# A change to a kernel

A Trainium2 kernel in raw Bass. Each change is traced through the code before it is run; then its result is given, and at the end why.

## The kernel

This version passes the check below. Parts that the changes do not touch are left out, as marked.

~~~python
from contextlib import ExitStack
import concourse.bass as bass
from concourse import mybir
ALU = mybir.AluOpType
ACT = mybir.ActivationFunctionType
F32 = mybir.dt.float32
BF16 = mybir.dt.bfloat16
I32 = mybir.dt.int32
AX_X = mybir.AxisListType.X
ds = bass.ds
P = 128
UNROLL = 4
BY_DMA = (2, 1)
BY_PE = tuple(UNROLL - n for n in BY_DMA)
SUM_BANKS = 2
RUN = 5
def build_gnn(nc, x, src, dst, edge_type, edge_weight, rel, msg_w, msg_b, upd_w, upd_b, gate_w, gate_b, out):
    N, C = x.shape
    H = C // 2
    E = src.shape[0]
    R = rel.shape[0]
    NB = -(-N // P)
    NBX = NB + 1
    LAST = N - (NB - 1) * P
    ER = max(d for d in range(1, P + 1) if E % d == 0)
    EC = E // ER
    T = -(-((E + NB * (P - 1)) // P) // (2 * UNROLL)) * 2 * UNROLL
    G = T // UNROLL
    PAIRS = G // 2
    RT = max(d for d in range(1, P + 1) if R % d == 0)
    RK = R // RT
    W0 = H + 2
    W1 = C + 2
    SPAN = RUN * P
    assert -(-(E + NB * (SPAN - 1)) // SPAN) <= G and E + SPAN <= T * P
    STEPS = -(-E // SPAN)
    FAR = float(2 * NBX * P)
    DST_ACT = NB - NB // 2
    SRC_ACT = NB // 2 + 1
    EPS = 1e-5
    B4 = 4
    CB = C // B4
    BN = max(d for d in range(1, 2 * UNROLL) if NB % d == 0)
    BATCHES = NB // BN
    BN_C = BN * C
    PIECES = [(0, UNROLL), (UNROLL, BN)]
    assert UNROLL < BN <= 7 and BATCHES % 2 and BATCHES > 3
    NCUM = NBX + 3
    FB = 5
    assert EC % FB == 0 and C == 2 * P
    rec_dram = nc.dram_tensor("edge_records", [E + P, 4], F32).ap()
    row_dram = nc.dram_tensor("rows_by_source", [T * P, W0], F32).ap()
    h_dram = nc.dram_tensor("scaled_nodes", [NB * P, W1], F32).ap()
    r_dram = nc.dram_tensor("gated_relations", [R, W1], F32).ap()
    x_halves = x.rearrange("n (h c) -> (n h) c", h=2)
    with ExitStack() as ctx:
        def sb(name, shape, dt):
            return ctx.enter_context(nc.sbuf_tensor(name, shape, dt))
        def sem(name):
            return ctx.enter_context(nc.semaphore(name))
        bank = [ctx.enter_context(nc.psum_tensor(f"bank{k}", [P, 512], F32)) for k in range(8)]
# ... lines 62 to 133 left out
        gate = sb("gate", [P, RK], F32)
        bias_col = sb("bias_col", [P, 2], F32)
        ring = sb("ring", [P, 2 * UNROLL * W1 * 2], F32)
        hg = [ring[:, q * UNROLL * W1:(q + 1) * UNROLL * W1] for q in range(2)]
        rg = [ring[:, (2 + q) * UNROLL * W1:(3 + q) * UNROLL * W1] for q in range(2)]
        xg = [ring[:, q * UNROLL * H:(q + 1) * UNROLL * H] for q in range(2)]
        xs = [ring[:, (2 * H + q * W0) * UNROLL:(2 * H + (q + 1) * W0) * UNROLL] for q in range(2)]
        RING_USED = 2 * (H + W0) * UNROLL
        out_rows = [ring[:, RING_USED + q * UNROLL * W0:RING_USED + (q + 1) * UNROLL * W0] for q in range(2)]
        run_rows = [ring[:, RING_USED + q * RUN * W0:RING_USED + (q + 1) * RUN * W0] for q in range(2)]
        RING_USED += 2 * RUN * W0
        gate_wb, bias_raw = (ring[:, RING_USED + k * C:RING_USED + (k + 1) * C] for k in range(2))
        run_base = ring[:, RING_USED + 2 * C:RING_USED + 2 * C + G]
        assert RING_USED + 2 * C + G <= 4 * UNROLL * W1
        onehot = [sb(f"onehot{q}", [P, UNROLL * P], BF16) for q in range(2)]
# ... lines 149 to 156 left out
        block_onehot = [sb(f"block_onehot{q}", [P, UNROLL * NBX], BF16) for q in range(2)]
        position = sb("position", [P, UNROLL], F32)
        ranked_sb = sb("ranked_sb", [P, UNROLL * NBX], F32)
        gather_idx = [sb(f"gather_idx{q}", [P, UNROLL], I32) for q in range(2)]
        type_idx = [sb(f"type_idx{q}", [P, UNROLL], I32) for q in range(2)]
        type_col = [sb(f"type_col{q}", [P, BY_PE[q]], F32) for q in range(2)]
        scatter_idx = [sb(f"scatter_idx{q}", [P, UNROLL], I32) for q in range(2)]
        type_onehot = [rg[q][0:RT, BY_DMA[q] * W1:BY_DMA[q] * W1 + RK * BY_PE[q] * P // 2].bitcast(BF16) for q in range(2)]
        assert RK * P // 2 <= W1
        types_bf = onehot[0]
        type_bank = bank[SUM_BANKS]
        row_bank = [[bank[SUM_BANKS + 1 + BY_PE[0] * q + t] for t in range(BY_PE[q])] for q in range(2)]
        product = [sb(f"product{q}", [P, UNROLL * W1], F32) for q in range(2)]
# ... lines 170 to 187 left out
        row_out_bank = [bank[2 + q] for q in range(2)]
# ... lines 189 to 219 left out
        ones_set = sem("ones_set")
# ... lines 221 to 254 left out
        position_ready = sem("position_ready")
        scatter_idx_ready = sem("scatter_idx_ready")
        onehot_turned_done = sem("onehot_turned_done")
        onehot_turned_copied = sem("onehot_turned_copied")
        rows_done = sem("rows_done")
        rows_ready = sem("rows_ready")
        rows_stored = [sem(f"rows_stored{q}") for q in range(2)]
        idx_ready = sem("idx_ready")
        weight0_ready = sem("weight0_ready")
        x_gathered = [sem(f"x_gathered{q}") for q in range(2)]
        x_scaled = sem("x_scaled")
        local0_ready = sem("local0_ready")
        onehot0_ready = sem("onehot0_ready")
# ... lines 268 to 321 left out
        out_stored = [sem(f"out_stored{q}") for q in range(2)]
        def blocks_of(ap, width, first, n):
            return ap.rearrange("(b p) c -> p b c", p=P)[:, ds(first, n), 0:width]
        def tiles(ap, n):
            return ap.rearrange("p (s c) -> p s c", s=n)
        def columns(engine, table, first, n, most):
            _, values = nc.values_load_multi_w_load_instructions(
                table[0:1, ds(first, n)], engines=(engine,), min_val=0, max_val=most,
                skip_runtime_bounds_check_because="the tables hold only what most allows")
            return values
        GATHERED = [16 * (UNROLL + BY_DMA[q]) for q in range(2)]
        block = ctx.enter_context(nc.Block())
        @block.sync
        def _(sp):
            def as_rows(a):
                return a.rearrange("(p c) -> p c", p=ER)
# ... lines 338 to 346 left out
            def blocks(w):
                return [[w[0], w[1], w[2], w[3]], [w[1], w[0], w[3], w[2]],
                        [w[2], w[3], w[0], w[1]], [w[3], w[2], w[1], w[0]]]
            for m, w in enumerate((msg_w, upd_w)):
                for o, line in enumerate(blocks(w)):
                    for c, piece in enumerate(line):
                        p0, c0 = (o % 2) * CB, (2 * m + o // 2) * C + c * CB
                        sp.dma_start(w_nat[p0:p0 + CB, c0:c0 + CB], piece).then_inc(weights_in, 16)
            sp.dma_start(tiles(rel_sb[0:RT, :], RK), rel.rearrange("(k p) c -> p k c", p=RT)).then_inc(weights_in, 16)
            sp.dma_start(gate_wb[:, :], gate_w.broadcast_to([P, C])).then_inc(weights_in, 16)
            sp.dma_start(gate_bb[:, :], gate_b.rearrange("(a b) -> a b", b=1).broadcast_to([P, 1])).then_inc(weights_in, 16)
# ... lines 358 to 370 left out
            sp.wait_ge(rel_ready, 1)
            sp.dma_start(r_dram.rearrange("(k p) c -> p k c", p=RT), tiles(rel_out[0:RT, :], RK)).then_inc(rel_stored, 16)
            def load_run(i, q):
                off = sp.value_load(run_offset[0:1, ds(i * 2 + q, 1)], min_val=0, max_val=E)
                sp.dma_start(run_rows[q], row_dram[ds(off, SPAN), :].rearrange("(p j) c -> p (j c)", j=RUN)
                             ).then_inc(run_in[q], 16)
            sp.wait_ge(run_tables_ready, 2)
            for q in range(2):
                sp.wait_ge(rows_stored[q], 16 * UNROLL * PAIRS)
            load_run(0, 0)
            load_run(0, 1)
            with sp.Fori(1, PAIRS) as i:
                for q in range(2):
                    sp.wait_ge(run_summed, i * 2 + (q + 1))
                    load_run(i, q)
            def store_h(g):
                for h, (first, end) in enumerate(PIECES):
                    sp.wait_ge(h_built, g * 2 + (h + 5))
                    sp.dma_start(blocks_of(h_dram, W1, g * BN + first, end - first),
                                 tiles(h_rows[h][:, 0:(end - first) * W1], end - first)).then_inc(h_stored[h], 16)
            with sp.Fori(0, BATCHES) as g:
                store_h(g)
            def store_out(g, q):
                sp.wait_ge(out_built, g + 1)
                sp.dma_start(blocks_of(out[0:(NB - 1) * P, :], C, g * BN, BN), tiles(y_out[q], BN)).then_inc(out_stored[q], 16)
            with sp.Fori(0, (BATCHES - 1) // 2) as i:
                for q in range(2):
# ... lines 398 to 400 left out
            sp.dma_start(blocks_of(out[0:(NB - 1) * P, :], C, NB - BN, BN - 1),
                         tiles(y_out[0][:, 0:(BN - 1) * C], BN - 1)).then_inc(out_stored[0], 16)
            sp.wait_ge(out_stored[0], 16 * ((BATCHES + 1) // 2 + 1))
            sp.wait_ge(out_stored[1], 16 * (BATCHES // 2))
        @block.gpsimd
        def _(pool):
# ... lines 407 to 451 left out
            pool.wait_ge(pad_stored, 16)
            pool.sem_inc(rec_ready, 1)
            pool.wait_ge(tables_ready, 3)
            pool.memset(src_sum, 0.0).then_inc(src_sum_zero, 1)
            pool.wait_ge(src_counted, 1)
            pool.memset(acc0[:, :], 0.0).then_inc(acc0_zero, 1)
            pool.wait_ge(ones_set, 4)
            def scatter_rows(n, q):
                pool.wait_ge(scatter_idx_ready, n)
                pool.wait_ge(key_ready, n)
                pool.wait_ge(rows_ready, n + 2)
                pool.sem_inc(wait_holder, 1)
                for s in range(UNROLL):
                    pool.indirect_dma_start(row_dram, bass.IndirectOffsetOnAxis(ap=scatter_idx[q][:, s:s + 1], axis=0),
                                            out_rows[q][:, s * W0:(s + 1) * W0], None).then_inc(rows_stored[q], 16)
            with pool.Fori(0, PAIRS) as i:
                for q in range(2):
                    scatter_rows(i * 2 + (q + 1), q)
            def gather_rows(n, q):
                pool.wait_ge(idx_ready, n)
                pool.wait_ge(x_scaled, n)
                pool.sem_inc(wait_holder, 1)
                for s in range(UNROLL):
                    pool.indirect_dma_start(xg[q][:, s * H:(s + 1) * H], None, x_halves,
                                            bass.IndirectOffsetOnAxis(ap=gather_idx[q][:, s:s + 1], axis=0)
                                            ).then_inc(x_gathered[q], 16)
# ... lines 478 to 484 left out
            pool.wait_ge(run_added, G + 2)
            pool.dma_start(tiles(rel_rest, RK), r_dram.rearrange("(k p) c -> p k c", p=RT)).then_inc(rel_loaded, 16)
            pool.wait_ge(rel_loaded, 16)
            for k in range(3):
# ... lines 489 to 510 left out
        def _(act):
# ... lines 512 to 522 left out
            def rec_col(i, q, f):
                return records[:, ds(i * (8 * UNROLL) + 4 * UNROLL * q, 4 * UNROLL)].rearrange(
                    "p (s f) -> p s f", f=4)[:, :, f]
            def indices0(i, q, peel=False):
                if not peel:
                    act.wait_ge(x_gathered[q], i * (16 * UNROLL))
                act.activation(gather_idx[q][:, :], rec_col(i, q, 1), ACT.Copy, scale=2.0, bias=1.0).then_inc(idx_ready, 1)
            def columns0(i, q):
                act.wait_ge(rec_in, i * (32 * UNROLL) + 32 * UNROLL)
                act.copy(src_int[q][:, :], rec_col(i, q, 1)).then_inc(src_int_ready, 1)
                act.wait_ge(rows_ready, i * 2 + (q + 1))
                act.copy(weight[q][:, :], rec_col(i, q, 2)).then_inc(weight_ready, 1)
            def copy_turned_onehot(n, q):
                act.wait_ge(onehot_turned_done, n)
                act.copy(onehot_turned[q][:, :], onehot_turned_bank[q]).then_inc(onehot_turned_copied, 1)
            def weigh_rows(i, q, peel=False):
                n = i * 2 + (q + 1)
                act.wait_ge(weight_ready, n)
                act.wait_ge(rows_done, n)
                if not peel:
                    act.wait_ge(rows_stored[q], i * (16 * UNROLL))
                for s in range(UNROLL):
                    scaled = act.mul(out_rows[q][:, s * W0:s * W0 + H], row_out_bank[q][:, s * P:s * P + H],
                                     weight[q][:, s:s + 1])
                scaled.then_inc(rows_ready, 1)
            def forward(i, q, peel=False, last=False):
                if not (last and q):
                    following = (i, 1) if q == 0 else (i + 1, 0)
                    columns0(*following)
                    copy_turned_onehot(i * 2 + (q + 2), 1 - q)
                weigh_rows(i, q, peel)
            act.sem_inc(rows_ready, 2)
            act.sem_inc(x_scaled, 2)
            columns0(0, 0)
            for q in range(2):
                indices0(0, q, peel=True)
            copy_turned_onehot(1, 0)
            for q in range(2):
                forward(0, q, peel=True)
            act.wait_ge(gate_lin, RK + 1)
            act.activation(gate[0:RT, :], gate_z[0:RT, :], ACT.Sigmoid, bias=gate_bb[0:RT, :]).then_inc(gate_ready, 1)
            with act.Fori(1, PAIRS - 1) as i:
                for q in range(2):
                    forward(i, q)
            for q in range(2):
                forward(PAIRS - 1, q, last=True)
            def backward(i, q, last=False):
                n = i * 2 + (q + 1)
                act.wait_ge(x_scaled, n)
                act.copy(weight[q][:, :], rec_col(i, q, 2)).then_inc(weight_ready, 1)
                act.wait_ge(weight_ready, n + G)
                act.wait_ge(x_gathered[q], i * (16 * UNROLL) + 16 * UNROLL)
                act.wait_ge(summed, n)
                for s in range(UNROLL):
                    scaled = act.mul(xs[q][:, s * W0:s * W0 + H], xg[q][:, s * H:(s + 1) * H], weight[q][:, s:s + 1])
                scaled.then_inc(x_scaled, 1)
                if not last:
                    indices0(i + 1, q)
# ... lines 581 to 587 left out
            for m in range(2):
                for o, c in ((0, 3), (1, 2), (2, 3)):
                    p0, c0 = (o % 2) * CB, (2 * m + o // 2) * C + c * CB
                    act.mul(w_nat[p0:p0 + CB, c0:c0 + CB], w_nat[p0:p0 + CB, c0:c0 + CB], -1.0).then_inc(negated, 1)
            for k in range(2):
                act.wait_ge(folded, 1 + k)
# ... lines 594 to 604 left out
            def node_roots(q, n):
                act.wait_ge(eps_added, n)
                act.activation(roots[q][:, :], under_root[q][:, :], ACT.Sqrt).then_inc(roots_ready, 1)
            def scaled_rows(i, g, q, first):
                act.wait_ge(x1_ready, g + 1)
                for h, (j0, end) in enumerate(PIECES):
# ... lines 611 to 618 left out
                    act.copy(tiles(h_rows[h][:, 0:(end - j0) * W1], end - j0)[:, :, C:C + 2],
                             tiles(rroots[q][:, 2 * j0:2 * end], end - j0)).then_inc(h_built, 1)
            node_roots(0, 1)
            scaled_rows(0, 0, 0, True)
# ... lines 623 to 629 left out
            scaled_rows((BATCHES - 1) // 2, BATCHES - 1, 0, False)
            def type_columns(i, q, peel):
                if not peel:
                    act.wait_ge(types_spread, i * 2 + (q - 1))
                act.copy(type_col[q][:, :], rec_col(i, q, 3)[:, BY_DMA[q]:UNROLL]).then_inc(type_col_ready, 1)
            def copy_types(q, n, peel):
                act.wait_ge(types_spread, n)
                if not peel:
                    act.wait_ge(type_onehot_ready, n - 1)
                act.activation(types_bf[:, 0:BY_PE[q] * P], type_bank[:, 0:BY_PE[q] * P], ACT.Copy, scale=1.0, bias=-float(R // 2)
                               ).then_inc(types_copied, 1)
            def indices1(i, q, peel):
                if not peel:
                    act.wait_ge(rows_gathered[q], i * GATHERED[q])
                act.copy(gather_idx[q][:, :], rec_col(i, q, 1))
                act.copy(type_idx[q][:, :], rec_col(i, q, 3)).then_inc(idx1_ready, 1)
# ... lines 646 to 656 left out
            def stage(b, p):
                act.copy(staged[p], acc1[:, ds(b * W1, C)]).then_inc(staged_ready, 1)
            def copy_turned(b, p):
                act.wait_ge(turned_done, b + 1)
                act.copy(turned[p], turned_bank[:, 0:C]).then_inc(turned_copied, 1)
            def root(q, n):
                act.wait_ge(eps1_added, n)
                act.activation(roots[q][:, 0:BN], under_root[q][:, 0:BN], ACT.Sqrt).then_inc(std_ready, 1)
            def turn_batch(i, q, last=False):
                for j in range(BN):
                    b = i * (2 * BN) + (q * BN + j)
                    p = (q * BN + j) % 2
                    copy_turned(b, p)
                    if not last or j < BN - 2:
                        stage(b + 2, p)
# ... lines 672 to 686 left out
        def _(dve):
            count = [0]
            def link(ins):
                count[0] += 1
                ins.then_inc(prep, 1)
                dve.wait_ge(prep, count[0])
# ... lines 693 to 749 left out
            TH = T // 2
# ... lines 751 to 783 left out
            for b in range(1, SRC_ACT):
                link(dve.tensor_scalar(src_count_junk, src_block_bf, float(b), 0.0, ALU.is_lt, ALU.add,
                                       accum_out=cum_src[0:ER, b:b + 1]))
            dve.wait_ge(counted_act, NB - DST_ACT + NB - SRC_ACT)
            dve.tensor_scalar(cum_src[0:ER, SRC_ACT:NB], cum_src_act[0:ER, SRC_ACT:NB], float(EC), 0.5, ALU.add,
                              ALU.mult).then_inc(src_counted, 1)
            for q in range(2):
                dve.memset(tiles(out_rows[q], UNROLL)[:, :, H:H + 1], 1.0).then_inc(ones_set, 1)
                dve.memset(tiles(xs[q], UNROLL)[:, :, H:H + 1], 1.0).then_inc(ones_set, 1)
            def field(i, q, f):
                return records[:, ds(i * (8 * UNROLL) + 4 * UNROLL * q, 4 * UNROLL)].rearrange(
                    "p (s f) -> p s f", f=4)[:, :, f]
            def bcast(ap, n=P):
                return ap.unsqueeze(2).broadcast_to([P, ap.shape[1], n])
            def every(ap, n=UNROLL):
                return ap.unsqueeze(1).broadcast_to([P, n, ap.shape[1]])
            def keys(i, q):
                n = i * 2 + (q + 1)
                dve.wait_ge(rec_in, i * (32 * UNROLL) + 32 * UNROLL)
                dve.tensor_tensor(local[q][:, :], field(i, q, 0),
                                  tile_base[:, ds(i * (2 * UNROLL) + q * UNROLL, UNROLL)],
                                  ALU.subtract).then_inc(local_ready, 1)
                dve.wait_ge(local_ready, n)
                dve.tensor_scalar(not_neg[:, :], local[q][:, :], 0.0, None, ALU.is_ge).then_inc(not_neg_ready, 1)
                dve.wait_ge(src_int_ready, n)
                dve.tensor_scalar(src_block[:, :], src_int[q][:, :], P.bit_length() - 1, None,
                                  ALU.arith_shift_right).then_inc(src_block_ready, 1)
                dve.tensor_tensor(tiles(onehot[q][:, :], UNROLL), every(iota_free[:, :]), bcast(local[q][:, :]),
                                  ALU.is_equal).then_inc(onehot_ready, 1)
                dve.wait_ge(not_neg_ready, n)
                dve.scalar_tensor_tensor(out=valid[q][:, :], in0=local[q][:, :], scalar=float(P), in1=not_neg[:, :],
                                         op0=ALU.is_lt, op1=ALU.mult).then_inc(valid_ready, 1)
                dve.wait_ge(src_block_ready, n)
                dve.wait_ge(valid_ready, n)
                dve.scalar_tensor_tensor(out=block_rel[:, :], in0=src_block[:, :], scalar=float(NB), in1=valid[q][:, :],
                                         op0=ALU.subtract, op1=ALU.mult).then_inc(block_rel_ready, 1)
            def source_blocks(q, n):
                dve.wait_ge(block_rel_ready, n)
                dve.tensor_tensor(tiles(block_onehot[q][:, :], UNROLL), every(iota_block[:, :]), bcast(block_rel[:, :], NBX),
                                  ALU.is_equal).then_inc(block_onehot_ready, 1)
            def source_keys(i, q, peel=False):
                if not peel:
                    dve.wait_ge(rows_stored[q], i * (16 * UNROLL))
                dve.scalar_tensor_tensor(out=tiles(out_rows[q], UNROLL)[:, :, H + 1], in0=field(i, q, 1), scalar=FAR,
                                         in1=valid[q][:, :], op0=ALU.subtract, op1=ALU.mult).then_inc(key_ready, 1)
            def positions(q, n):
                dve.wait_ge(ranked, n)
                dve.tensor_tensor(ranked_sb[:, :], rank_bank[:, 0:UNROLL * NBX], block_onehot[q][:, :],
                                  ALU.mult).then_inc(ranked_copied, 1)
                dve.wait_ge(ranked_copied, n)
                dve.tensor_reduce(position[:, :], tiles(ranked_sb[:, :], UNROLL), AX_X, ALU.add).then_inc(position_ready, 1)
                dve.wait_ge(position_ready, n)
                dve.tensor_copy(scatter_idx[q][:, :], position[:, :]).then_inc(scatter_idx_ready, 1)
            def forward(i, q, last=False, peel=False):
                n = i * 2 + (q + 1)
                following = None if last and q else (i, 1) if q == 0 else (i + 1, 0)
                if following:
                    keys(*following)
                positions(q, n)
                if following:
                    source_blocks(1 - q, n + 1)
                    source_keys(*following, peel=peel and q == 0)
            keys(0, 0)
            source_blocks(0, 1)
            source_keys(0, 0, peel=True)
            for q in range(2):
                forward(0, q, peel=True)
            dve.wait_ge(prep_pe, 6)
            link(dve.tensor_copy(runs[0:NBX, 0:2], bank[5][0:NBX, 0:2]))
            link(dve.tensor_tensor(runs[0:NBX, 2:3], runs[0:NBX, 1:2], runs[0:NBX, 0:1], ALU.subtract))
            link(dve.tensor_scalar(runs[0:NBX, 2:3], runs[0:NBX, 2:3], -0.5, 1.0 / SPAN, ALU.add, ALU.mult))
            dve.tensor_scalar(run_below, iota_t[0:NBX, 0:STEPS], runs[0:NBX, 2:3], 0.0, ALU.is_lt, ALU.add,
                              accum_out=runs[0:NBX, 3:4]).then_inc(run_counted, 1)
# ... lines 857 to 880 left out
            dve.wait_ge(gate_lin, RK)
            dve.tensor_reduce(gate_z[0:RT, :], tiles(rel_out[0:RT, :], RK), AX_X, ALU.add).then_inc(gate_lin, 1)
            dve.wait_ge(gate_ready, 1)
            for k in range(RK):
                link(dve.tensor_scalar(rel_out[0:RT, k * W1:k * W1 + C], rel_sb[0:RT, k * C:(k + 1) * C],
                                       gate[0:RT, k:k + 1], None, ALU.mult))
            dve.tensor_copy(tiles(rel_out[0:RT, :], RK)[:, :, C:C + 1].rearrange("p k a -> p (k a)"),
                            gate[0:RT, :]).then_inc(rel_ready, 1)
            link(dve.tensor_copy(upd_bias[:, :].rearrange("p (c b) -> p b c", b=B4),
                                 bias_raw[:, :].rearrange("p (b c) -> p b c", b=B4)))
            with dve.Fori(1, PAIRS - 1) as i:
                for q in range(2):
                    forward(i, q)
            for q in range(2):
                forward(PAIRS - 1, q, last=True)
            def onehots0(i, q):
                n = i * 2 + (q + 1)
                dve.tensor_tensor(local[q][:, :], field(i, q, 0),
                                  tile_base[:, ds(i * (2 * UNROLL) + q * UNROLL, UNROLL)],
                                  ALU.subtract).then_inc(local0_ready, 1)
                dve.wait_ge(local0_ready, n)
                dve.wait_ge(summed, n)
                dve.tensor_tensor(tiles(onehot_w[q][:, :], UNROLL), every(iota_free[:, :]), bcast(local[q][:, :]),
                                  ALU.is_equal).then_inc(onehot0_ready, 1)
            def run_onehots(i, q):
                n = i * 2 + (q + 1)
                dve.wait_ge(run_in[q], i * 16 + 16)
                dve.wait_ge(run_summed, n)
                dve.scalar_tensor_tensor(out=tiles(run_onehot[q], RUN), in0=bcast(tiles(run_rows[q], RUN)[:, :, H + 1]),
                                         scalar=run_base[:, ds(i * 2 + q, 1)], in1=every(iota_free[:, :], RUN),
                                         op0=ALU.subtract, op1=ALU.is_equal).then_inc(run_onehot_ready, 1)
            def add_sums(cols, q, n):
                dve.wait_ge(summed, n + 2)
                for s in range(UNROLL):
                    here = acc0[:, ds(cols[s], H + 1)]
                    dve.wait_ge(acc0_added, n * UNROLL + UNROLL + s)
                    dve.tensor_tensor(here, here, sum_bank[q][s], ALU.add).then_inc(acc0_added, 1)
            def add_run(cols, q, n):
                here = src_sum[:, ds(cols[UNROLL], H + 1)]
                dve.wait_ge(run_summed, n + 2)
                dve.wait_ge(run_added, n + 1)
                dve.tensor_tensor(here, here, run_bank[q], ALU.add).then_inc(run_added, 1)
            def backward(i, q, last=False):
                n = i * 2 + (q + 1)
                following = None if last and q else (i, 1) if q == 0 else (i + 1, 0)
                cols = columns(mybir.EngineType.DVE, sum_col, i * (2 * UNROLL + 2) + q * (UNROLL + 1), UNROLL + 1, NB * W0)
                if following:
                    onehots0(*following)
                add_sums(cols, q, n)
                if following:
                    run_onehots(*following)
                add_run(cols, q, n)
# ... lines 933 to 960 left out
            dve.wait_ge(x_tail_in, 16)
            def pairs_of(ap, k):
                return ap.rearrange("p (j two) -> p j two", two=2)[:, :, k]
            def mean_and_var(y, q, n, under, stats_sem, var_sem, eps_sem):
                for j in range(BN):
                    bn = dve.bn_stats(stats[:, 6 * j:6 * j + 6], y[q][:, j * C:(j + 1) * C])
                bn.then_inc(stats_sem, 1)
                dve.wait_ge(stats_sem, n)
                dve.sem_inc(wait_holder, 1)
                for j in range(BN):
                    bn = dve.bn_aggr(mean_var[q][:, 2 * j:2 * j + 2], stats[:, 6 * j:6 * j + 6])
                bn.then_inc(var_sem, 1)
                dve.wait_ge(var_sem, n)
                dve.tensor_scalar(under, pairs_of(mean_var[q], 1), EPS, None, ALU.add).then_inc(eps_sem, 1)
# ... lines 975 to 988 left out
            def normalise0(q, n):
                dve.wait_ge(roots_ready, n)
                dve.reciprocal(rroots[q][:, :], roots[q][:, :]).then_inc(rroots_ready, 1)
                dve.wait_ge(rroots_ready, n)
                for j in range(BN):
                    here = y0[q][:, j * C:(j + 1) * C]
                    y = dve.tensor_scalar(here, here, mean_var[q][:, 2 * j:2 * j + 1], rroots[q][:, 2 * j + 1:2 * j + 2],
                                          ALU.subtract, ALU.mult)
                y.then_inc(x1_ready, 1)
            def keep_updates(i, q):
                for j in range(BN):
                    b = i * (2 * BN) + (q * BN + j)
                    dve.wait_ge(x1_linear_done, b + 1)
                    dve.tensor_tensor(nodes[:, ds(b * C, C)], linear_bank[j][:, 0:C], upd_bias[:, :],
                                      ALU.add).then_inc(nodes_ready, 1)
# ... lines 1004 to 1019 left out
            def locals1(i, q):
                dve.tensor_tensor(local[q][:, :], field(i, q, 0),
                                  tile_base[:, ds(i * (2 * UNROLL) + q * UNROLL, UNROLL)],
                                  ALU.subtract).then_inc(local1_ready, 1)
            def onehots(i, q):
                n = i * 2 + (q + 1)
                dve.wait_ge(local1_ready, n)
                dve.wait_ge(summed1, n * UNROLL)
                dve.tensor_tensor(tiles(onehot_w[q][:, :], UNROLL), every(iota_free[:, :]), bcast(local[q][:, :]),
                                  ALU.is_equal).then_inc(onehot1_ready, 1)
            def type_onehots(q, n):
                dve.wait_ge(types_copied, n)
                for k in range(RK):
                    eq = dve.tensor_scalar(type_onehot[q][:, k * BY_PE[q] * P:(k + 1) * BY_PE[q] * P],
                                           types_bf[0:RT, 0:BY_PE[q] * P],
                                           iota_type[0:RT, k:k + 1], None, ALU.is_equal)
                eq.then_inc(type_onehot_ready, 1)
            def products(i, q):
                n = i * 2 + (q + 1)
                dve.wait_ge(rows_gathered[q], i * GATHERED[q] + GATHERED[q])
                dve.wait_ge(summed1, n * UNROLL)
                dma_rows = slice(0, BY_DMA[q] * W1)
                dve.tensor_tensor(product[q][:, dma_rows], hg[q][:, dma_rows], rg[q][:, dma_rows],
                                  ALU.mult).then_inc(tile_product_ready, 1)
                for t in range(BY_PE[q]):
                    here = slice((BY_DMA[q] + t) * W1, (BY_DMA[q] + t) * W1 + C + 1)
                    dve.wait_ge(rel_rows_ready, i * sum(BY_PE) + (q * BY_PE[0] + t + 1))
                    dve.tensor_tensor(product[q][:, here], hg[q][:, here], row_bank[q][t][:, 0:C + 1],
                                      ALU.mult).then_inc(tile_product_ready if t < BY_PE[q] - 1 else product_ready, 1)
            def add_sums1(i, q, cols, which):
                n = i * 2 + (q + 1)
                for s in which:
                    here = acc1[:, ds(cols[s], C + 1)]
                    dve.wait_ge(summed1, n * UNROLL + UNROLL + s + 1)
                    dve.wait_ge(acc1_added, n * UNROLL + s)
                    dve.tensor_tensor(here, here, bank[s % SUM_BANKS][:, 0:C + 1], ALU.add).then_inc(acc1_added, 1)
# ... lines 1056 to 1095 left out
            def normalise1(q, n, i=None):
                dve.wait_ge(std_ready, n)
                dve.reciprocal(rroots[q][:, 0:BN], roots[q][:, 0:BN]).then_inc(rstd_ready, 1)
                dve.wait_ge(rstd_ready, n)
                if i is not None:
                    dve.wait_ge(out_stored[q], i * 16)
                for j in range(BN):
                    y = dve.tensor_scalar(y_out[q][:, j * C:(j + 1) * C], y1[q][:, j * C:(j + 1) * C],
                                          mean_var[q][:, 2 * j:2 * j + 1], rroots[q][:, j:j + 1],
                                          ALU.subtract, ALU.mult)
                y.then_inc(out_built, 1)
# ... lines 1107 to 1120 left out
        def _(pe):
# ... lines 1122 to 1134 left out
            TH = T // 2
# ... lines 1136 to 1154 left out
            def turn_onehots(q, n):
                pe.wait_ge(onehot_ready, n)
                for s in range(UNROLL):
                    mm = pe.transpose(onehot_turned_bank[q][:, s * P:(s + 1) * P], onehot[q][:, s * P:(s + 1) * P],
                                      ident_bf[:, :])
                mm.then_inc(onehot_turned_done, 1)
            def count_blocks(q, own, others):
                here = block_onehot[q]
                mm = pe.matmul(rank_bank[:, 0:UNROLL * NBX], own[:, :], here[:, :], start=False, stop=False,
                               skip_group_check=True)
                for s in range(UNROLL):
                    first, end = others(s)
                    if first < end:
                        mm = pe.matmul(tiles(rank_bank[:, 0:UNROLL * NBX], UNROLL)[:, first:end, :], ones_bf[:, :],
                                       here[:, s * NBX:(s + 1) * NBX].unsqueeze(1).broadcast_to([P, end - first, NBX]),
                                       start=False, stop=False, skip_group_check=True)
                return mm
            def earlier_edges(q, n):
                pe.wait_ge(block_onehot_ready, n)
                count_blocks(q, later_bf, lambda s: (s + 1, UNROLL)).then_inc(ranked, 1)
            def remaining_edges(q, n):
                pe.wait_ge(ranked_copied, n)
                count_blocks(q, upto_bf, lambda s: (0, s))
            def dst_rows(cols, q, n):
                pe.wait_ge(onehot_turned_copied, n)
                pe.wait_ge(rows_ready, n)
                for s in range(UNROLL):
                    mm = pe.matmul(row_out_bank[q][:, s * P:(s + 1) * P], onehot_turned[q][:, s * P:(s + 1) * P],
                                   nodes[:, ds(cols[s], H)], start=True, stop=True)
                mm.then_inc(rows_done, 1)
            def forward(i, q, last=False, first=False):
                n = i * 2 + (q + 1)
                cols = columns(mybir.EngineType.PE, node_col, i * (2 * UNROLL) + q * UNROLL, UNROLL, NB * C)
                if not first:
                    remaining_edges(1 - q, n - 1)
                earlier_edges(q, n)
                if not (last and q):
                    turn_onehots(1 - q, n + 1)
                dst_rows(cols, q, n)
            turn_onehots(0, 1)
            forward(0, 0, first=True)
            forward(0, 1)
            pe.wait_ge(run_counted, 1)
            pe.matmul(bank[5][0:NBX, 8:9], later[0:NBX, 0:NBX], runs[0:NBX, 3:4], start=True,
                      stop=True).then_inc(prep_pe, 1)
            pe.wait_ge(run_sel, 1)
            pe.matmul(bank[6][:, 0:G], runs[0:NBX, 7:8].broadcast_to([NBX, P]), in_run, start=True, stop=True)
            pe.matmul(bank[7][:, 0:G], runs[0:NBX, 5:6].broadcast_to([NBX, P]), in_run, start=True,
                      stop=True).then_inc(prep_pe, 1)
            with pe.Fori(1, PAIRS - 1) as i:
                for q in range(2):
                    forward(i, q)
            for q in range(2):
                forward(PAIRS - 1, q, last=True)
            def dst_sums(i, q):
                n = i * 2 + (q + 1)
                pe.wait_ge(onehot0_ready, n)
                pe.wait_ge(x_scaled, n + 2)
                pe.wait_ge(acc0_added, n * UNROLL)
                for s in range(UNROLL):
                    mm = pe.matmul(sum_bank[q][s], onehot_w[q][:, s * P:(s + 1) * P], xs[q][:, s * W0:s * W0 + H + 1],
                                   start=True, stop=True)
                mm.then_inc(summed, 1)
            def run_sums(i, q):
                n = i * 2 + (q + 1)
                pe.wait_ge(run_onehot_ready, n)
                pe.wait_ge(run_added, n)
                for j in range(RUN):
                    mm = pe.matmul(run_bank[q], run_onehot[q][:, j * P:(j + 1) * P], run_rows[q][:, j * W0:j * W0 + H + 1],
                                   start=(j == 0), stop=(j == RUN - 1))
                mm.then_inc(run_summed, 1)
            pe.sem_inc(summed, 2)
            pe.sem_inc(run_summed, 2)
            pe.wait_ge(ones_set, 4)
            pe.wait_ge(rows_ready, G + 2)
            with pe.Fori(0, PAIRS) as i:
                for q in range(2):
                    dst_sums(i, q)
                    run_sums(i, q)
            pe.wait_ge(acc0_added, UNROLL * (G + 2))
# ... lines 1235 to 1254 left out
            def turn0(n, q, j):
                if j:
                    pe.wait_ge(x1_turned_copied, n - 1)
                for k in range(2):
                    mm = pe.transpose(turned_bank[:, k * P:(k + 1) * P], y0[q][:, j * C + k * P:j * C + (k + 1) * P],
                                      ident[:, :])
                mm.then_inc(x1_turned, 1)
# ... lines 1262 to 1281 left out
            pe.sem_inc(summed1, 2 * UNROLL)
            def spread_types(q, n, first=False):
                pe.wait_ge(type_col_ready, n)
                if not first:
                    pe.wait_ge(types_copied, n - 1)
                for t in range(BY_PE[q]):
                    mm = pe.matmul(type_bank[:, t * P:(t + 1) * P], type_col[q][:, t:t + 1].broadcast_to([P, P]),
                                   ident[:, :], start=True, stop=True)
                mm.then_inc(types_spread, 1)
            def relation_rows(q, n, t, parts=(0, 1, 2)):
                pe.wait_ge(type_onehot_ready, n)
                for part in parts:
                    for k in range(RK):
                        c0 = (k * BY_PE[q] + t) * P
                        mm = pe.matmul(row_bank[q][t][:, 0:C + 1], type_onehot[q][:, c0:c0 + P],
                                       rel_part[part][:, k * W1:k * W1 + C + 1], start=(part == 0 and k == 0),
                                       stop=(part == 2 and k == RK - 1))
                if 2 in parts:
                    mm.then_inc(rel_rows_ready, 1)
# ... lines 1301 to 1333 left out
            def turn(b, p, first=False):
                pe.wait_ge(staged_ready, b + 1)
                if not first:
                    pe.wait_ge(turned_copied, b)
                for k in range(2):
                    mm = pe.transpose(turned_bank[:, k * P:(k + 1) * P], staged[p][:, k * P:(k + 1) * P], ident[:, :])
                mm.then_inc(turned_done, 1)
            def batch1(i, q, last=False):
                for j in range(BN):
                    b = i * (2 * BN) + (q * BN + j)
                    p = (q * BN + j) % 2
                    if not last or j < BN - 1:
                        turn(i * (2 * BN) + (q * BN + j + 1), 1 - p)
                    pe.wait_ge(turned_copied, b + 1)
                    pe.wait_ge(agg_ready, b + 1)
                    for k in range(2):
                        mm = pe.matmul(linear_bank[j][:, 0:C], turned[p][:, k * P:(k + 1) * P],
                                       both_t[:, k * C:(k + 1) * C], start=(k == 0), stop=(k == 1))
                    mm.then_inc(linear_done, 1)
# ... lines 1353 to 1358 left out
_INS = ['x', 'src', 'dst', 'edge_type_500', 'edge_weight', 'L1_gnn_relation_emb', 'L1_gnn_msg_w', 'L1_gnn_msg_b',
        'L1_gnn_upd_w', 'L1_gnn_upd_b', 'L1_gnn_gate_w', 'L1_gnn_gate_b']
def kernel(**inputs):
# ... lines 1362 to 1367 left out
    for name in _INS:
        a = _np.ascontiguousarray(inputs[name])
        arrays[f"in_{name}_dram"] = a
        args.append(nc.dram_tensor(f"in_{name}_dram", a.shape, _mybir.dt.from_np(a.dtype), kind="ExternalInput").ap())
    shape = tuple(inputs['x'].shape)
    args.append(nc.dram_tensor("out_0_dram", shape, _mybir.dt.float32, kind="ExternalOutput").ap())
# ... lines 1374 to 1377 left out
~~~

## The check

Each version is built for the chip and then run in the instruction-level simulator with its race detector on. The run must end, and the outputs must be finite and agree with the reference within bounds. A version can fail by a data race, a semaphore race, a deadlock, NaN or inf, wrong values, a read of memory that it has not written, or a refusal by the build. The simulator fills memory that was never written with NaN and refuses most reads of bytes that still belong to an earlier tile. The race detector takes semaphore waits and drains, with what follows from them, as order. Queue order serves between TensorE's matmuls and transposes, except in the row-tile case below; on another engine it does not order a compute instruction's write after an earlier compute instruction's read, whatever the distance. It also counts as data races, when nothing orders them, two engines on one PSUM bank and 32-partition quadrant, reads included; two matmuls from different row tiles of one tiling mode into one bank and quadrant; and two Pool instructions in which different Q7 cores both read or both write the same 16 partitions, the cores being counted from each operand's start partition. A wait on an engine's compute instruction covers its earlier compute instructions. Most reads of SBUF or PSUM bytes last written under another tensor's name are refused, padding included.

## Change 1, to the kernel above

~~~diff
--- before.py
+++ after.py
@@ -14,6 +14,7 @@
 BY_PE = tuple(UNROLL - n for n in BY_DMA)
 SUM_BANKS = 2
 RUN = 5
+DEEP = 4
 def build_gnn(nc, x, src, dst, edge_type, edge_weight, rel, msg_w, msg_b, upd_w, upd_b, gate_w, gate_b, out):
     N, C = x.shape
     H = C // 2
@@ -24,9 +25,10 @@
     LAST = N - (NB - 1) * P
     ER = max(d for d in range(1, P + 1) if E % d == 0)
     EC = E // ER
-    T = -(-((E + NB * (P - 1)) // P) // (2 * UNROLL)) * 2 * UNROLL
+    T = -(-((E + NB * (P - 1)) // P) // (DEEP * UNROLL)) * DEEP * UNROLL
     G = T // UNROLL
     PAIRS = G // 2
+    ROUNDS = G // DEEP
     RT = max(d for d in range(1, P + 1) if R % d == 0)
     RK = R // RT
     W0 = H + 2
@@ -137,9 +139,10 @@
         hg = [ring[:, q * UNROLL * W1:(q + 1) * UNROLL * W1] for q in range(2)]
         rg = [ring[:, (2 + q) * UNROLL * W1:(3 + q) * UNROLL * W1] for q in range(2)]
         xg = [ring[:, q * UNROLL * H:(q + 1) * UNROLL * H] for q in range(2)]
-        xs = [ring[:, (2 * H + q * W0) * UNROLL:(2 * H + (q + 1) * W0) * UNROLL] for q in range(2)]
-        RING_USED = 2 * (H + W0) * UNROLL
-        out_rows = [ring[:, RING_USED + q * UNROLL * W0:RING_USED + (q + 1) * UNROLL * W0] for q in range(2)]
+        xs = [ring[:, (2 + q) * UNROLL * W0:(3 + q) * UNROLL * W0] for q in range(2)]
+        RING_USED = 4 * UNROLL * W0
+        out_rows = ([ring[:, RING_USED + m * UNROLL * W0:RING_USED + (m + 1) * UNROLL * W0] for m in range(2)]
+                    + [ring[:, m * UNROLL * W0:(m + 1) * UNROLL * W0] for m in range(2)])
         run_rows = [ring[:, RING_USED + q * RUN * W0:RING_USED + (q + 1) * RUN * W0] for q in range(2)]
         RING_USED += 2 * RUN * W0
         gate_wb, bias_raw = (ring[:, RING_USED + k * C:RING_USED + (k + 1) * C] for k in range(2))
@@ -160,7 +163,7 @@
         gather_idx = [sb(f"gather_idx{q}", [P, UNROLL], I32) for q in range(2)]
         type_idx = [sb(f"type_idx{q}", [P, UNROLL], I32) for q in range(2)]
         type_col = [sb(f"type_col{q}", [P, BY_PE[q]], F32) for q in range(2)]
-        scatter_idx = [sb(f"scatter_idx{q}", [P, UNROLL], I32) for q in range(2)]
+        scatter_idx = [sb(f"scatter_idx{m}", [P, UNROLL], I32) for m in range(DEEP)]
         type_onehot = [rg[q][0:RT, BY_DMA[q] * W1:BY_DMA[q] * W1 + RK * BY_PE[q] * P // 2].bitcast(BF16) for q in range(2)]
         assert RK * P // 2 <= W1
         types_bf = onehot[0]
@@ -258,7 +261,7 @@
         onehot_turned_copied = sem("onehot_turned_copied")
         rows_done = sem("rows_done")
         rows_ready = sem("rows_ready")
-        rows_stored = [sem(f"rows_stored{q}") for q in range(2)]
+        rows_stored = [sem(f"rows_stored{m}") for m in range(DEEP)]
         idx_ready = sem("idx_ready")
         weight0_ready = sem("weight0_ready")
         x_gathered = [sem(f"x_gathered{q}") for q in range(2)]
@@ -375,8 +378,8 @@
                 sp.dma_start(run_rows[q], row_dram[ds(off, SPAN), :].rearrange("(p j) c -> p (j c)", j=RUN)
                              ).then_inc(run_in[q], 16)
             sp.wait_ge(run_tables_ready, 2)
-            for q in range(2):
-                sp.wait_ge(rows_stored[q], 16 * UNROLL * PAIRS)
+            for m in range(DEEP):
+                sp.wait_ge(rows_stored[m], 16 * UNROLL * ROUNDS)
             load_run(0, 0)
             load_run(0, 1)
             with sp.Fori(1, PAIRS) as i:
@@ -455,18 +458,20 @@
             pool.memset(src_sum, 0.0).then_inc(src_sum_zero, 1)
             pool.wait_ge(src_counted, 1)
             pool.memset(acc0[:, :], 0.0).then_inc(acc0_zero, 1)
-            pool.wait_ge(ones_set, 4)
-            def scatter_rows(n, q):
+            pool.wait_ge(ones_set, 6)
+            def scatter_rows(n, m):
                 pool.wait_ge(scatter_idx_ready, n)
                 pool.wait_ge(key_ready, n)
                 pool.wait_ge(rows_ready, n + 2)
                 pool.sem_inc(wait_holder, 1)
                 for s in range(UNROLL):
-                    pool.indirect_dma_start(row_dram, bass.IndirectOffsetOnAxis(ap=scatter_idx[q][:, s:s + 1], axis=0),
-                                            out_rows[q][:, s * W0:(s + 1) * W0], None).then_inc(rows_stored[q], 16)
-            with pool.Fori(0, PAIRS) as i:
-                for q in range(2):
-                    scatter_rows(i * 2 + (q + 1), q)
+                    pool.indirect_dma_start(row_dram, bass.IndirectOffsetOnAxis(ap=scatter_idx[m][:, s:s + 1], axis=0),
+                                            out_rows[m][:, s * W0:(s + 1) * W0], None).then_inc(rows_stored[m], 16)
+            with pool.Fori(0, ROUNDS) as k:
+                for m in range(DEEP):
+                    scatter_rows(k * DEEP + (m + 1), m)
+            for m in range(2, DEEP):
+                pool.wait_ge(rows_stored[m], 16 * UNROLL * ROUNDS)
             def gather_rows(n, q):
                 pool.wait_ge(idx_ready, n)
                 pool.wait_ge(x_scaled, n)
@@ -535,37 +540,37 @@
             def copy_turned_onehot(n, q):
                 act.wait_ge(onehot_turned_done, n)
                 act.copy(onehot_turned[q][:, :], onehot_turned_bank[q]).then_inc(onehot_turned_copied, 1)
-            def weigh_rows(i, q, peel=False):
-                n = i * 2 + (q + 1)
+            def weigh_rows(k, m, peel=False):
+                n, q = k * DEEP + (m + 1), m % 2
                 act.wait_ge(weight_ready, n)
                 act.wait_ge(rows_done, n)
                 if not peel:
-                    act.wait_ge(rows_stored[q], i * (16 * UNROLL))
+                    act.wait_ge(rows_stored[m], k * (16 * UNROLL))
                 for s in range(UNROLL):
-                    scaled = act.mul(out_rows[q][:, s * W0:s * W0 + H], row_out_bank[q][:, s * P:s * P + H],
+                    scaled = act.mul(out_rows[m][:, s * W0:s * W0 + H], row_out_bank[q][:, s * P:s * P + H],
                                      weight[q][:, s:s + 1])
                 scaled.then_inc(rows_ready, 1)
-            def forward(i, q, peel=False, last=False):
-                if not (last and q):
-                    following = (i, 1) if q == 0 else (i + 1, 0)
-                    columns0(*following)
-                    copy_turned_onehot(i * 2 + (q + 2), 1 - q)
-                weigh_rows(i, q, peel)
+            def forward(k, m, peel=False, last=False):
+                q = m % 2
+                if not (last and m == DEEP - 1):
+                    columns0(k * (DEEP // 2) + (m + 1) // 2, 1 - q)
+                    copy_turned_onehot(k * DEEP + (m + 2), 1 - q)
+                weigh_rows(k, m, peel)
             act.sem_inc(rows_ready, 2)
             act.sem_inc(x_scaled, 2)
             columns0(0, 0)
             for q in range(2):
                 indices0(0, q, peel=True)
             copy_turned_onehot(1, 0)
-            for q in range(2):
-                forward(0, q, peel=True)
+            for m in range(DEEP):
+                forward(0, m, peel=True)
             act.wait_ge(gate_lin, RK + 1)
             act.activation(gate[0:RT, :], gate_z[0:RT, :], ACT.Sigmoid, bias=gate_bb[0:RT, :]).then_inc(gate_ready, 1)
-            with act.Fori(1, PAIRS - 1) as i:
-                for q in range(2):
-                    forward(i, q)
-            for q in range(2):
-                forward(PAIRS - 1, q, last=True)
+            with act.Fori(1, ROUNDS - 1) as k:
+                for m in range(DEEP):
+                    forward(k, m)
+            for m in range(DEEP):
+                forward(ROUNDS - 1, m, last=True)
             def backward(i, q, last=False):
                 n = i * 2 + (q + 1)
                 act.wait_ge(x_scaled, n)
@@ -787,8 +792,9 @@
             dve.wait_ge(counted_act, NB - DST_ACT + NB - SRC_ACT)
             dve.tensor_scalar(cum_src[0:ER, SRC_ACT:NB], cum_src_act[0:ER, SRC_ACT:NB], float(EC), 0.5, ALU.add,
                               ALU.mult).then_inc(src_counted, 1)
+            for m in range(DEEP):
+                dve.memset(tiles(out_rows[m], UNROLL)[:, :, H:H + 1], 1.0).then_inc(ones_set, 1)
             for q in range(2):
-                dve.memset(tiles(out_rows[q], UNROLL)[:, :, H:H + 1], 1.0).then_inc(ones_set, 1)
                 dve.memset(tiles(xs[q], UNROLL)[:, :, H:H + 1], 1.0).then_inc(ones_set, 1)
             def field(i, q, f):
                 return records[:, ds(i * (8 * UNROLL) + 4 * UNROLL * q, 4 * UNROLL)].rearrange(
@@ -821,33 +827,35 @@
                 dve.wait_ge(block_rel_ready, n)
                 dve.tensor_tensor(tiles(block_onehot[q][:, :], UNROLL), every(iota_block[:, :]), bcast(block_rel[:, :], NBX),
                                   ALU.is_equal).then_inc(block_onehot_ready, 1)
-            def source_keys(i, q, peel=False):
+            def source_keys(k, m, peel=False):
+                i, q = k * (DEEP // 2) + m // 2, m % 2
                 if not peel:
-                    dve.wait_ge(rows_stored[q], i * (16 * UNROLL))
-                dve.scalar_tensor_tensor(out=tiles(out_rows[q], UNROLL)[:, :, H + 1], in0=field(i, q, 1), scalar=FAR,
+                    dve.wait_ge(rows_stored[m], k * (16 * UNROLL))
+                dve.scalar_tensor_tensor(out=tiles(out_rows[m], UNROLL)[:, :, H + 1], in0=field(i, q, 1), scalar=FAR,
                                          in1=valid[q][:, :], op0=ALU.subtract, op1=ALU.mult).then_inc(key_ready, 1)
-            def positions(q, n):
+            def positions(m, n):
+                q = m % 2
                 dve.wait_ge(ranked, n)
                 dve.tensor_tensor(ranked_sb[:, :], rank_bank[:, 0:UNROLL * NBX], block_onehot[q][:, :],
                                   ALU.mult).then_inc(ranked_copied, 1)
                 dve.wait_ge(ranked_copied, n)
                 dve.tensor_reduce(position[:, :], tiles(ranked_sb[:, :], UNROLL), AX_X, ALU.add).then_inc(position_ready, 1)
                 dve.wait_ge(position_ready, n)
-                dve.tensor_copy(scatter_idx[q][:, :], position[:, :]).then_inc(scatter_idx_ready, 1)
-            def forward(i, q, last=False, peel=False):
-                n = i * 2 + (q + 1)
-                following = None if last and q else (i, 1) if q == 0 else (i + 1, 0)
+                dve.tensor_copy(scatter_idx[m][:, :], position[:, :]).then_inc(scatter_idx_ready, 1)
+            def forward(k, m, last=False, peel=False):
+                n, q = k * DEEP + (m + 1), m % 2
+                following = not (last and m == DEEP - 1)
                 if following:
-                    keys(*following)
-                positions(q, n)
+                    keys(k * (DEEP // 2) + (m + 1) // 2, 1 - q)
+                positions(m, n)
                 if following:
                     source_blocks(1 - q, n + 1)
-                    source_keys(*following, peel=peel and q == 0)
+                    source_keys(k + (m + 1) // DEEP, (m + 1) % DEEP, peel=peel and m < DEEP - 1)
             keys(0, 0)
             source_blocks(0, 1)
             source_keys(0, 0, peel=True)
-            for q in range(2):
-                forward(0, q, peel=True)
+            for m in range(DEEP):
+                forward(0, m, peel=True)
             dve.wait_ge(prep_pe, 6)
             link(dve.tensor_copy(runs[0:NBX, 0:2], bank[5][0:NBX, 0:2]))
             link(dve.tensor_tensor(runs[0:NBX, 2:3], runs[0:NBX, 1:2], runs[0:NBX, 0:1], ALU.subtract))
@@ -888,11 +896,11 @@
                             gate[0:RT, :]).then_inc(rel_ready, 1)
             link(dve.tensor_copy(upd_bias[:, :].rearrange("p (c b) -> p b c", b=B4),
                                  bias_raw[:, :].rearrange("p (b c) -> p b c", b=B4)))
-            with dve.Fori(1, PAIRS - 1) as i:
-                for q in range(2):
-                    forward(i, q)
-            for q in range(2):
-                forward(PAIRS - 1, q, last=True)
+            with dve.Fori(1, ROUNDS - 1) as k:
+                for m in range(DEEP):
+                    forward(k, m)
+            for m in range(DEEP):
+                forward(ROUNDS - 1, m, last=True)
             def onehots0(i, q):
                 n = i * 2 + (q + 1)
                 dve.tensor_tensor(local[q][:, :], field(i, q, 0),
@@ -1225,7 +1233,7 @@
                 mm.then_inc(run_summed, 1)
             pe.sem_inc(summed, 2)
             pe.sem_inc(run_summed, 2)
-            pe.wait_ge(ones_set, 4)
+            pe.wait_ge(ones_set, 6)
             pe.wait_ge(rows_ready, G + 2)
             with pe.Fori(0, PAIRS) as i:
                 for q in range(2):
~~~

### Trace

1. The hunks, in the diff's order.
 - Constants: `DEEP = 4` is added, `T` is rounded up to `DEEP * UNROLL` = 16 tiles, and `ROUNDS = G // DEEP` is added.
 - Ring: `xs` moves, `RING_USED` becomes `4 * UNROLL * W0`, and `out_rows` gets four members, two of them at the head of `ring`, over `xg`.
 - `scatter_idx` and `rows_stored` get four members each.
 - SP: waits for four `rows_stored` at `16 * UNROLL * ROUNDS` before `load_run`.
 - Pool: `ones_set` 6, `scatter_rows(n, m)` in rounds of four, then a wait on `rows_stored[2]` and `[3]` before the gathers.
 - ACT: `weigh_rows` and `forward` take `(k, m)`; the peeled part covers four groups.
 - DVE: four memsets of `out_rows`; `source_keys` and `forward` take `(k, m)`, `positions` takes `(m, n)`; the peeled part covers four groups.
 - PE: only `pe.wait_ge(ones_set, 4)` becomes 6. The PE `forward` and its peel are not in the diff.

2. Divisibility. `T` is a multiple of 16 and `UNROLL` is 4, so `G` is a multiple of 4 and `ROUNDS * 4 == G == PAIRS * 2`. No group is lost by any engine.

3. Ring offsets, in floats. `C == 2 * P` gives C = 256, H = 128, W0 = 130, W1 = 258.
 - `xg` is 0..512 and 512..1024. `xs` is 1040..1560 and 1560..2080.
 - `out_rows[0]` is 2080..2600, `[1]` 2600..3120, `[2]` 0..520, `[3]` 520..1040.
 - `run_rows` is 2080..2730 and 2730..3380. `gate_wb` and `bias_raw` end at 3892, then comes `run_base` of G columns.
 - The assertion is 3892 + G <= 4128, so G <= 236; before it was 3876 + G, so G <= 252. N and E are not printed, so only the narrow band above 236 could trip it. This remains a small open risk of a build refusal.

4. Can a gather overwrite `out_rows[2]` or `[3]` while a scatter still reads them? `xg[1]` starts at 512, inside `out_rows[2]`, so both buffers matter to both gathers. Pool waits `rows_stored[m] >= 16 * UNROLL * ROUNDS` for m = 2 and 3. That is the full count of every scatter on those semaphores, and the Trainium skill states that the full count means the data has landed. The scatters in turn waited for `rows_ready`, `key_ready` and `ones_set`, so the ACT and DVE writes are ordered too. SP waits for all four before `run_rows` reuses `out_rows[0]` and `[1]`. Both overlaps are ordered.

5. Reuse of `out_rows[m]` and `scatter_idx[m]`. In round k = 1, m = 0, n = 5, DVE `source_keys(1, 0)` comes from `forward(0, 3, peel=True)`, where `peel and m < DEEP - 1` is false. It therefore waits `rows_stored[0] >= 64`, the whole of round 0. `positions(0, 5)` follows in the next `forward`, so `scatter_idx[0]` is also free. ACT `weigh_rows(1, 0)` waits for the same 64. The next round's increments on that semaphore need `key_ready` 5 and `rows_ready` 7, which come after these waits, so no later scatter can fill the count. A middle trip k gives k * 64 in the same way, and the final waits are at 64 * ROUNDS.

6. Indices of the following group. For k = 0, m = 1 the following group is n = 3: `keys(0 * 2 + 2 // 2, 0)` = `keys(1, 0)`, and inside it n = 1 * 2 + 1 = 3. For m = 3: `keys(k * 2 + 2, 0)`, n = 4k + 5. On ACT, `columns0` uses the same expression and `copy_turned_onehot(k * 4 + m + 2, 1 - q)` has the right n. The last call is skipped for m = 3 in the last round. The numbers agree.

7. The ones columns. DVE increments `ones_set` four times for `out_rows` and twice for `xs`, six in all; Pool and PE wait for 6. That closes.

8. What stands between the peeled groups and the loops? The peel on ACT and DVE grew from two groups to four, and work is interleaved there with PE. Does PE supply four groups before it asks DVE for something later?
 - PE runs `turn_onehots(0, 1)`, `forward(0, 0, first=True)` and `forward(0, 1)`. Its `earlier_edges(q, n)` ends in `.then_inc(ranked, 1)`, so `ranked` reaches 2.
 - In the same two calls `turn_onehots` goes to n = 3 and `dst_rows` raises `rows_done` to 2.
 - PE then executes `pe.wait_ge(run_counted, 1)`. Its `pe.Fori(1, PAIRS - 1)`, which would produce n = 3, stands after that wait.

9. Where does `run_counted` come from? DVE increments it on `dve.tensor_scalar(run_below, ...).then_inc(run_counted, 1)`. That instruction follows `for m in range(DEEP): forward(0, m, peel=True)` in program order.

10. DVE by hand.
 - `forward(0, 0)`: `keys` for n = 2, then `positions(0, 1)` waits `ranked >= 1`, which PE supplies.
 - `forward(0, 1)`: `keys` for n = 3, `positions(1, 2)` waits `ranked >= 2`, which is supplied, then `source_blocks(0, 3)`.
 - `forward(0, 2)`: `keys` for n = 4, then `positions(2, 3)` executes `dve.wait_ge(ranked, 3)`. The third increment belongs to PE's `forward` for n = 3, behind `pe.wait_ge(run_counted, 1)`.
 DVE waits for PE, and PE waits for an instruction behind DVE's wait. In the version before, DVE's peel stopped after n = 2 and needed only `ranked` 2, so `run_counted` was reachable.

11. Could another increment open the cycle? The printed increment of `ranked` is the one in `earlier_edges`. An extra initial one would let DVE read `rank_bank` for group n before its matmuls, which would not fit the use `positions(q, n)` makes of it. An earlier `run_counted` would release the matmul on `runs[0:NBX, 3:4]` before that column is written. Neither fits the protocol of the version that passes, and the printed lines show neither.

12. ACT is caught as well. In its four-group peel, `weigh_rows(0, 2)` waits `rows_done >= 3`, but PE has produced only 2. Pool needs `scatter_idx_ready` 3 and stops, and SP never sees the final `rows_stored`. No engine can break the cycle, and the timing of instructions does not matter.

13. Weighing. The ring overlaps, the slot reuse and the counts of `ones_set` and `rows_stored` close on printed waits. The ring assertion could matter only for G above 236. The cycle DVE `ranked` 3 → PE `run_counted` 1 → DVE is met on every schedule, in the first round, before any output. The forecast is a deadlock.

Verdict before the run: it deadlocks (chance of passing: 2 in 100).

### Result

The version deadlocked.

~~~text
DeadlockException: Deadlock detected!
simulate(): machine quiescent with 28 timeline(s) still parked — deadlock:
  core 0 I-1988: parked on SemWait { wait: SyncWait { sync_type: semaphore, id: 152, ant_name: Some("ranked"), wait_mode: sem_ge_imm, wait_value: Some(3), wait_reg: None }, receive_overhead_ns: 7 }
  core 0 I-231: parked on SemWait { wait: SyncWait { sync_type: semaphore, id: 134, ant_name: Some("rel_ready"), wait_mode: sem_ge_imm, wait_value: Some(1), wait_reg: None }, receive_overhead_ns: 0 }
  core 0 I-4427: parked on SemWait { wait: SyncWait { sync_type: semaphore, id: 117, ant_name: Some("run_counted"), wait_mode: sem_ge_imm, wait_value: Some(1), wait_reg: None }, receive_overhead_ns: 29 }
[cut]
~~~

## Trying a fix

Steps 8 to 12 found this. `ranked` 3 is DVE's wait in `positions(2, 3)`; `run_counted` 1 is PE's. `rel_ready` 1, SP's, follows from DVE stopping. The rest is cut. Splitting both the DVE and ACT peels restores the hand-over after two groups.

~~~diff
--- before.py
+++ after.py
@@ -563,8 +563,10 @@
                 indices0(0, q, peel=True)
             copy_turned_onehot(1, 0)
-            for m in range(DEEP):
+            for m in range(2):
                 forward(0, m, peel=True)
             act.wait_ge(gate_lin, RK + 1)
             act.activation(gate[0:RT, :], gate_z[0:RT, :], ACT.Sigmoid, bias=gate_bb[0:RT, :]).then_inc(gate_ready, 1)
+            for m in range(2, DEEP):
+                forward(0, m, peel=True)
             with act.Fori(1, ROUNDS - 1) as k:
                 for m in range(DEEP):
@@ -855,5 +857,5 @@
             source_blocks(0, 1)
             source_keys(0, 0, peel=True)
-            for m in range(DEEP):
+            for m in range(2):
                 forward(0, m, peel=True)
             dve.wait_ge(prep_pe, 6)
@@ -897,4 +899,6 @@
             link(dve.tensor_copy(upd_bias[:, :].rearrange("p (c b) -> p b c", b=B4),
                                  bias_raw[:, :].rearrange("p (b c) -> p b c", b=B4)))
+            for m in range(2, DEEP):
+                forward(0, m, peel=True)
             with dve.Fori(1, ROUNDS - 1) as k:
                 for m in range(DEEP):
~~~

DVE now reaches `run_counted` after `ranked` 2, and ACT reaches `gate_ready` after `rows_done` 2, as in the passing version. PE can then enter its loop for n = 3. Groups 3 and 4 keep `peel=True`, since their slots are fresh, and every count stays the same. The remaining risk is a left-out use of the head of `ring`, now under `out_rows[2]` and `[3]`, or a left-out wait that the deadlock hid. The printed waits favour a pass. Chance of passing: 84 in 100.

The patched version passed the check.

The run confirms that the split peels remove the deadlock and that the four-deep slots give right values; it says nothing of a chip, where the patched version was not run. The patch cures the fault and gives up no part of the change. The ACT hunk was not tested alone. By the code it is needed: an unsplit ACT would await `onehot_turned_done` 4 before raising `gate_ready`, for which DVE waits before building group 4's one-hots.

## Why change 1 failed

The deciding rule comes from the code: each engine executes its waits in program order, and two waits on different engines never end when the increment that each needs lies behind the other. Before the change DVE, ACT and PE each peeled two groups, so they met at the same point. The Trainium skill's page on debugging hangs names an unsatisfiable set of semaphore waits as a cause, so a chip would hang too.

The trace in hindsight. Steps 8 to 10 decided it. Step 4, "both buffers matter to both gathers", is false: `xg[0]` is 0..512 and meets only `out_rows[2]` (0..520); `xg[1]` (512..1024) meets both. Step 12, "`weigh_rows(0, 2)` waits `rows_done >= 3`", names a wait that ACT does not reach: `copy_turned_onehot(4, 1)` comes first and needs `onehot_turned_done` 4, while PE supplied 3. The doubt of step 3 about G above 236 is settled for this input, because the failing version was already built and run with this ring, and the patched version keeps it. Step 11 partly rested on left-out lines and inferred that they hold no extra increment; the parked waits agree.

To carry over. When a peeled prologue is lengthened on some engines, count on every engine the groups that stand before the next cross-engine wait, and check that each producer supplies the last group its consumer needs before that wait.
